# A change to a kernel

A Trainium2 kernel in raw Bass. Each change is traced through the code before it is run; then its result is given, and at the end why.

## The inputs

From the reference program:

~~~python
kernel_name = 'mk_adaln_attn_ffn_d1_seqx_r8_3f3c92'
~~~

The reference program's inputs, by name, type and shape:

~~~text
x: float32 [8, 128, 512]
itok_B_3_7: int32 [8]
itok_B_0_2: int32 [8]
L0_cond_weight: float32 [8, 512, 512]
L0_attn_Wq: float32 [512, 512]
L0_attn_Wk: float32 [512, 128]
L0_attn_Wv: float32 [512, 128]
L0_attn_Wo: float32 [512, 512]
L0_attn_cos: float32 [512, 16]
L0_attn_sin: float32 [512, 16]
L0_cond2_W: float32 [512, 512]
L0_cond2_lora_A: float32 [5, 512, 32]
L0_cond2_lora_B_w: float32 [512, 32]
L0_ffn_W_base: float32 [512, 512]
L0_ffn_b_base: float32 [512]
L0_ffn_W_router: float32 [8, 512]
L0_ffn_A: float32 [8, 16, 512]
L0_ffn_B: float32 [8, 512, 16]
~~~

## The kernel

This version passes the check below. Parts that the changes do not touch are left out, as marked.

~~~python
from contextlib import ExitStack
import concourse.bass as bass
from concourse import mybir
ALU = mybir.AluOpType
ACT = mybir.ActivationFunctionType
AX_X = mybir.AxisListType.X
AX_XY = mybir.AxisListType.XY
F32 = mybir.dt.float32
F32R = mybir.dt.float32r
U32 = mybir.dt.uint32
I32 = mybir.dt.int32
BF16 = mybir.dt.bfloat16
P = 128
MASKED = -3.0e38
def build_program(nc, x, x_t, cond_ids, lora_ids, cond_w_t, w_q, w_kv, w_o, cos, sin, w2, lora_a, lora_b,
                  base_t, base_bias, router_t, experts_a_t, experts_b, out):
    BATCH, T, D = x.shape
    assert T == P
    KT = D // P
    HD = cos.shape[1]
    KV = w_kv.shape[1] // 2
# ... lines 22 to 27 left out
    EXPERTS = router_t.shape[1]
    RANK = experts_a_t.shape[1] // EXPERTS
    LR = lora_a.shape[2]
    GATES = EXPERTS + EXPERTS * RANK
    NCOND, NLORA = cond_w_t.shape[0], lora_a.shape[0]
    QK = D + KV
    QKV = D + 2 * KV
    FFN = GATES + D
# ... lines 36 to 40 left out
    with ExitStack() as ctx:
        def sb(name, shape, dt=F32):
            return ctx.enter_context(nc.sbuf_tensor(name, shape, dt))
        def sem(name):
            return ctx.enter_context(nc.semaphore(name))
# ... lines 46 to 52 left out
        bank = [ctx.enter_context(nc.psum_tensor(f"bank{i}", [P, 512], F32)) for i in range(8)]
# ... lines 54 to 56 left out
        qkv_w = pair("qkv_w", [P, KT, QKV])
        fused_w = pair("fused_w", [P, KT, FFN])
        lora_g = sb("lora_g", [P, FFN], F32R)
        cond_raw = sb("cond_raw", [P, KT, D])
        cond_w = pair("cond_w", [P, KT, D])
# ... lines 62 to 64 left out
        shared = sb("shared", [P, 2 * KT * FFN], F32R)
        def part(at, size):
            return shared[:, at:at + KT * size].rearrange("p (k n) -> p k n", k=KT)
        ffn_w = Pair(part(0, FFN), part(KT * FFN, FFN))
# ... lines 69 to 71 left out
        w2_w = Pair(*(late[:, n * KT * D:(n + 1) * KT * D].rearrange("p (k n) -> p k n", k=KT) for n in range(2)))
# ... lines 73 to 77 left out
        low_t = late[:, 5 * D + 2 * P:5 * D + 3 * P]
        lora_b_raw = sb("lora_b_raw", [P, KT, LR])
# ... lines 80 to 85 stand in the diff
        later_b = sb("later_b", [P, PAIRS, P], BF16)
        ident_b = sb("ident_b", [P, P], BF16)
# ... lines 88 to 93 left out
        expert_no = sb("expert_no", [P, EXPERTS])
# ... lines 95 to 105 left out
        thrown = sb("thrown", [P, 2, PAIRS, 2, P])
        later = thrown[:, 0, :, 0, :]
# ... lines 108 to 119 stand in the diff
        gates = sb("gates", [P, GATES])
        top = sb("top", [P, 8])
# ... lines 122 to 129 left out
        pick = sb("pick", [P, 2, EXPERTS])
        gate = sb("gate", [P, EXPERTS])
        hidden = sb("hidden", [P, EXPERTS * RANK])
        out_sb = sb("out_sb", [P, D])
        ids_in, tables_in, bias_in = sem("ids_in"), sem("tables_in"), sem("bias_in")
# ... lines 135 to 141 stand in the diff
        qkv_hi, o_hi, w2_hi, ffn_hi, b_hi = sem("qkv_hi"), sem("o_hi"), sem("w2_hi"), sem("ffn_hi"), sem("b_hi")
        qkv_lo, o_lo, w2_lo, ffn_lo, b_lo = sem("qkv_lo"), sem("o_lo"), sem("w2_lo"), sem("ffn_lo"), sem("b_lo")
        lb_hi, lb_lo, fused, fused_hi, fused_lo = (sem("lb_hi"), sem("lb_lo"), sem("fused"), sem("fused_hi"),
                                                   sem("fused_lo"))
        cond_hi, cond_lo, cond_lo_first, xt_hi, xt_lo = (sem("cond_hi"), sem("cond_lo"), sem("cond_lo_first"),
                                                         sem("xt_hi"), sem("xt_lo"))
        a_hi, a_lo = sem("a_hi"), sem("a_lo")
        c_done, c_copied, ct_done, ct_hi, ct_lo = (sem("c_done"), sem("c_copied"), sem("ct_done"), sem("ct_hi"),
                                                   sem("ct_lo"))
        q_done, kv_done, rope_q, rope_k, qk_ready, v_ready = (sem("q_done"), sem("kv_done"), sem("rope_q"),
                                                              sem("rope_k"), sem("qk_ready"), sem("v_ready"))
        qkt_done, q_hi, q_lo, k_hi, k_lo = sem("qkt_done"), sem("q_hi"), sem("q_lo"), sem("k_hi"), sem("k_lo")
        scored, maxed, max_split, max_t, max_spread = (sem("scored"), sem("maxed"), sem("max_split"), sem("max_t"),
                                                       sem("max_spread"))
        scored_t, exped, ctx_done = sem("scored_t"), sem("exped"), sem("ctx_done")
        ctx_turned, inverted, ctx_scaled, ctx_normed, ctx_hi, ctx_lo = (
            sem("ctx_turned"), sem("inverted"), sem("ctx_scaled"), sem("ctx_normed"), sem("ctx_hi"), sem("ctx_lo"))
        attn_done, x1_ready, x1b_ready = sem("attn_done"), sem("x1_ready"), sem("x1b_ready")
        x1t_done, x1t_hi, x1t_lo = sem("x1t_done"), sem("x1t_hi"), sem("x1t_lo")
        low_done, low_hi, low_lo = sem("low_done"), sem("low_hi"), sem("low_lo")
        base_done = sem("base_done")
        gates_done, gating, top_exped, x_base_added, hidden_ready = (
            sem("gates_done"), sem("gating"), sem("top_exped"), sem("x_base_added"), sem("hidden_ready"))
        ht_done, ht_hi, ht_lo, ffn_done, out_ready = (sem("ht_done"), sem("ht_hi"), sem("ht_lo"), sem("ffn_done"),
                                                      sem("out_ready"))
# ... lines 167 to 173 left out
        fused_cols = (slice(0, HALF), slice(HALF, FFN))
        fused_ps = lambda n: (x_ps, c_ps)[n % 2][:, 0:HALF]
# ... lines 176 to 182 stand in the diff
        block = ctx.enter_context(nc.Block())
        @block.sync
        def _(sp):
            def load_condition(g):
                n = sp.value_load(ids[0:1, g:g + 1], min_val=0, max_val=NCOND - 1)
                if g == 1:
                    sp.wait_ge(cond_lo_first, KT)
                else:
                    sp.wait_ge(cond_lo, KT * (g - 1))
                sp.wait_ge(xt_lo, g)
                sp.dma_start(cond_raw[:, :, :],
                             cond_w_t[bass.ds(n, 1), :, :].rearrange("a (k p) o -> p (a k) o", p=P)
                             ).then_inc(cond_in, 16)
                sp.dma_start(xt_raw[:, :, :], x_t[g:g + 1, :, :].rearrange("a (k p) s -> p (a k) s", p=P)
                             ).then_inc(xt_in, 16)
            def load_batch(b):
                n = sp.value_load(ids[0:1, b + BATCH:b + BATCH + 1], min_val=0, max_val=NLORA - 1)
                if b > 0:
                    sp.wait_ge(a_lo, b)
                sp.dma_start(a_raw[:, :, :], lora_a[bass.ds(n, 1), :, :].rearrange("a (k p) r -> p (a k) r", p=P)
                             ).then_inc(a_in, 16)
                if b > 0:
                    sp.wait_ge(x1_ready, b)
                sp.dma_start(x_nat[:, :], x[b:b + 1, :, :].rearrange("a s d -> s (a d)")).then_inc(x_in, 16)
# ... lines 207 to 250 stand in the diff
                    load_batch(t)
            store(LAST - 2)
            load_batch(LAST)
            store(LAST - 1)
            store(LAST)
            sp.wait_ge(out_free, 16 * (BATCH + 1))
        @block.gpsimd
        def _(pool):
            def tables():
# ... lines 260 to 263 left out
                pool.affine_select(out=ident[:, :], in_=ident[:, :], compare_op=ALU.not_equal, fill=1.0, base=0,
                                   pattern=[[-1, P]], channel_multiplier=1).then_inc(tables_made, 1)
                pool.affine_select(out=causal[:, :], in_=causal[:, :], compare_op=ALU.is_ge, fill=MASKED,
                                   base=0, pattern=[[-1, P]], channel_multiplier=1).then_inc(tables_made, 1)
                for j in range(PAIRS):
                    pool.wait_ge(tables_made, 2 + j)
                    pool.affine_select(out=later[tile_rows(j), :, :], in_=later[tile_rows(j), :, :],
                                       compare_op=ALU.is_ge, fill=MASKED, base=0, pattern=[[-TILE, PAIRS], [1, P]],
                                       channel_multiplier=-1).then_inc(tables_made, 1)
                pool.wait_ge(tables_made, 2 + PAIRS)
# ... lines 274 to 280 left out
            def split_xt(g):
                pool.wait_ge(xt_hi, g + 1)
                pool.tensor_tensor(xt.lo[:, :, :], xt_raw[:, :, :], f32(xt.hi[:, :, :]), ALU.subtract
                                   ).then_inc(xt_lo, 1)
            def split_condition(g, k):
                pool.wait_ge(cond_hi, KT * g + k + 1)
                pool.tensor_tensor(cond_w.lo[:, k, :], cond_raw[:, k, :], f32(cond_w.hi[:, k, :]), ALU.subtract
                                   ).then_inc(cond_lo, 1)
            def split_output():
                for k in range(KT):
                    pool.wait_ge(o_hi, k + 1)
                    pool.tensor_tensor(o_w.lo[:, k, :], stage_b[:, k * D:(k + 1) * D], f32(o_w.hi[:, k, :]),
                                       ALU.subtract).then_inc(o_lo, 1)
            def split_a(b):
                pool.wait_ge(a_hi, b + 1)
                pool.tensor_tensor(lora_aw[:, :, LOW_A, :], a_raw[:, :, :], f32(lora_aw[:, :, 0, :]), ALU.subtract
                                   ).then_inc(a_lo, 1)
            def add_rotated(f, multiplied, at, w):
                pool.wait_ge(multiplied, f + 1)
                pool.tensor_tensor(qk[:, at:at + w], rope_a[:, at:at + w], rope_b[:, at:at + w], ALU.add
                                   ).then_inc(qk_ready, 1)
            def add_bias(r):
# ... lines 303 to 305 left out
                if r > 0:
                    pool.wait_ge(out_ready, r)
# ... lines 308 to 313 stand in the diff
                if t == 1:
                    split_output()
                if prep:
                    split_condition(g, 0)
                    split_condition(g, 1)
                if batch(r):
                    split_a(r)
                if prep:
                    split_condition(g, 2)
                if batch(f):
                    add_rotated(f, rope_k, D, KV)
                    add_rotated(f, rope_q, 0, D)
                if prep:
                    split_condition(g, 3)
                    split_xt(g)
                if batch(r):
                    add_bias(r)
            for r in (LAST - 1, LAST):
                split_a(r)
                add_bias(r)
        @block.scalar
        def _(act):
            def copy(out, in_, scale=1.0):
                return nc.scalar.activation(out, in_, ACT.Copy, scale=scale)
            def split_xt(g):
                act.wait_ge(xt_in, 16 * (g + 1))
                copy(flat(xt.hi), flat(xt_raw)).then_inc(xt_hi, 1)
            def split_condition(g, ks):
                for k in ks:
                    if g == 0:
                        act.wait_ge(cond_first_in[k], 16)
# ... lines 345 to 364 stand in the diff
                copy(to, fused_ps(n)).then_inc(fused_hi, 1)
            def split_output():
                act.wait_ge(o_in, 16)
                act.wait_ge(fused, FUSED)
                for k in range(KT):
                    copy(o_w.hi[:, k, :], stage_b[:, k * D:(k + 1) * D]).then_inc(o_hi, 1)
                act.wait_ge(b_in, 16)
                copy(moe_b.hi, stage_c[:, :]).then_inc(b_hi, 1)
            def split_a(b):
                act.wait_ge(a_in, 16 * (b + 1))
                copy(lora_aw[:, :, 0:LOW_A, :], a_raw[:, :, :].unsqueeze(2).broadcast_to([P, KT, LOW_A, LR])
                     ).then_inc(a_hi, 1)
# ... lines 377 to 379 left out
            def copy_c(f):
                act.wait_ge(c_done, f + 1)
                copy(turn[:, :], y_ps[:, :]).then_inc(c_copied, 1)
            def split_hidden(q):
                act.wait_ge(ht_done, q + 1)
                copy(hidden_t.hi, d_ps[:, SIDE]).then_inc(ht_hi, 1)
            def split_c(f):
                act.wait_ge(ct_done, f + 1)
                copy(flat(c_t.hi), y_ps[:, :]).then_inc(ct_hi, 1)
            def spread_maxima(t):
                if t > 0:
                    act.wait_ge(scored_t, 8 * t)
                act.wait_ge(max_t, t + 1)
                for p in range(PER):
                    last = copy(max_rows[:, p, :], max_ps(t)[:, SIDE], own_p[:, p:p + 1])
                last.then_inc(max_spread, 1)
            def split_context(r):
                act.wait_ge(ctx_normed, r + 1)
                copy(flat(ctx_t.hi), ctx_n[:, :]).then_inc(ctx_hi, 1)
            def copy_v(f):
                act.wait_ge(kv_done, f + 1)
                if f == 0:
                    act.wait_ge(zeroed, 9)
                v = d_ps[:, KV:2 * KV].rearrange("s (j e d) -> s j e d", e=2, d=HD)
                for e in range(2):
                    copy(v_ones[f % 2][e][:, :, 0, :], v[:, :, e, :]).then_inc(v_ready, 1)
            def split_qk(f):
                act.wait_ge(qkt_done, f + 1)
                if f == 0:
                    act.wait_ge(owns_made, 3)
                for e in range(2):
# ... lines 411 to 418 stand in the diff
                    act.wait_ge(scored_t, 8 * t + PAIRS * e + j + 1)
                    nc.scalar.activation(probs_t[e][j], s_ps[j][:, :], ACT.Exp).then_inc(exped, 1)
            def split_x1(r):
                act.wait_ge(x1t_done, r + 1)
                copy(flat(x1_t.hi), attn_ps(r)[:, :]).then_inc(x1t_hi, 1)
            def split_low(r):
# ... lines 425 to 432 stand in the diff
                if batch(q):
                    exp_top(q)
                if batch(f):
# ... lines 436 to 481 stand in the diff
                    split_a(t)
            exp_top(LAST - 2)
            spread_maxima(LAST)
            split_context(LAST - 1)
            exp_scores(LAST, 0)
            split_hidden(LAST - 2)
            exp_scores(LAST, 1)
# ... lines 489 to 491 left out
            split_a(LAST)
# ... lines 493 to 499 left out
        def _(dve):
            def low_of(lo, value, hi):
                return nc.vector.tensor_tensor(lo, value, f32(hi), ALU.subtract)
            def owns():
                dve.wait_ge(tables_made, 1)
# ... lines 505 to 513 left out
                    nc.vector.tensor_copy(pick_max[e][:, :], own_max[:, e:e + 1].broadcast_to([P, P])
                                          ).then_inc(owns_made, 1)
# ... lines 516 to 543 stand in the diff
                if n < 2:
                    rows = slice(LOW_B * LR, (LOW_B + 1) * LR)
                    low_of(lora_g[rows, cols], fused_ps(n)[rows, :], lora_g[rows, cols]).then_inc(fused_lo, 1)
                else:
                    low_of(fused_w.lo[:, n // 2 - 1, cols], fused_ps(n), fused_w.hi[:, n // 2 - 1, cols]
                           ).then_inc(fused_lo, 1)
            def split_experts():
                dve.wait_ge(b_hi, 1)
                low_of(moe_b.lo, stage_c[:, :], moe_b.hi).then_inc(b_lo, 1)
            def maxima(t, p):
                dve.wait_ge(scored, PER * t + (2 if p < 2 else PER))
                if t > 0 or p > 1:
                    dve.wait_ge(maxed, HEADS * t + 2 * PAIRS * (p - 1))
                nc.vector.memset(waited[0:1, p:p + 1], 0.0)
                for j in range(PAIRS):
                    for e in range(2):
                        at = (p % 2) * 2 * P + e * P
                        nc.vector.tensor_tensor_reduce(thrown[:, p % 2, j, e, :], s_ps[j][:, at:at + P], causal[:, :], -1.0,
                                                       -MASKED, ALU.add, ALU.min,
                                                       neg_max[:, j, 2 * p + e:2 * p + e + 1]).then_inc(maxed, 1)
            def split_maxima(t):
                if t > 0:
                    dve.wait_ge(max_t, t)
                dve.wait_ge(maxed, HEADS * (t + 1))
                nc.vector.tensor_copy(max_cols[:, :, 0, :].bitcast(F32R), neg_max[:, :, :]).then_inc(max_split, 1)
                dve.wait_ge(max_split, 2 * t + 1)
                nc.vector.tensor_tensor(max_cols[:, :, 1, :], neg_max[:, :, :], max_cols[:, :, 0, :], ALU.subtract
                                        ).then_inc(max_split, 1)
# ... lines 572 to 592 left out
            def split_context(r):
                dve.wait_ge(ctx_hi, r + 1)
                low_of(flat(ctx_t.lo), ctx_n[:, :], flat(ctx_t.hi)).then_inc(ctx_lo, 1)
            def split_c(f):
                dve.wait_ge(ct_hi, f + 1)
                low_of(flat(c_t.lo), y_ps[:, :], flat(c_t.hi)).then_inc(ct_lo, 1)
# ... lines 599 to 608 left out
            def rotate_q(f):
                dve.wait_ge(q_done, f + 1)
                if f == 0:
                    dve.wait_ge(sin_signed, 1)
                else:
                    dve.wait_ge(qkt_done, f)
                rotate(f, y_ps, 0, D // HD).then_inc(rope_q, 1)
            def rotate_k(f):
                dve.wait_ge(v_ready, 2 * (f + 1))
                if f == 0:
                    dve.wait_ge(sin_signed, 1)
                else:
                    dve.wait_ge(qkt_done, f)
                rotate(f, d_ps, D, GROUPS).then_inc(rope_k, 1)
            def split_k(f):
                dve.wait_ge(k_hi, 2 * (f + 1))
                for e in range(2):
                    nc.vector.scalar_tensor_tensor(k_pad[f % 2].lo[:, e, :], d_ps[:, SIDE], own_e[:, e:e + 1],
                                                   f32(k_pad[f % 2].hi[:, e, :]), ALU.mult, ALU.subtract
                                                   ).then_inc(k_lo, 1)
            def split_q(f):
                dve.wait_ge(q_hi, f + 1)
                nc.vector.scalar_tensor_tensor(flat(q_t[f % 2].lo), y_ps[:, :], SCORE_SCALE,
                                               f32(flat(q_t[f % 2].hi)), ALU.mult, ALU.subtract).then_inc(q_lo, 1)
# ... lines 633 to 638 left out
            def split_x1(r):
                dve.wait_ge(x1t_hi, r + 1)
                low_of(flat(x1_t.lo), attn_ps(r)[:, :], flat(x1_t.hi)).then_inc(x1t_lo, 1)
# ... lines 642 to 646 left out
            def choose_experts(q):
                n = 6 * q
                dve.wait_ge(gates_done, q + 1)
                nc.vector.tensor_copy(gates[:, :], left_ps(q)[:, 0:GATES]).then_inc(gating, 1)
# ... lines 651 to 653 left out
                nc.vector.max(top[:, :], gates[:, 0:EXPERTS]).then_inc(gating, 1)
# ... lines 655 to 657 left out
                nc.vector.max_index(top_at[:, :], top[:, :], gates[:, 0:EXPERTS]).then_inc(gating, 1)
# ... lines 659 to 664 left out
            def gate_hidden(q):
# ... lines 666 to 682 left out
                nc.vector.tensor_tensor(hidden[:, :].rearrange("s (e n) -> s e n", n=RANK),
                                        gates[:, EXPERTS:GATES].rearrange("s (e n) -> s e n", n=RANK),
                                        gate[:, :].unsqueeze(2).broadcast_to([P, EXPERTS, RANK]), ALU.mult
                                        ).then_inc(hidden_ready, 1)
            def split_hidden(q):
                dve.wait_ge(ht_hi, q + 1)
                low_of(hidden_t.lo, d_ps[:, SIDE], hidden_t.hi).then_inc(ht_lo, 1)
            def add_out(q):
                dve.wait_ge(ffn_done, q + 1)
                dve.wait_ge(x_base_added, q + 1)
                dve.wait_ge(out_free, 16 * (q + 1))
                nc.vector.tensor_tensor(out_sb[:, LEFT:], right_ps(q)[:, 0:HALF], x1_bias[:, LEFT:], ALU.add)
# ... lines 695 to 728 stand in the diff
                    turn_context(r, 1)
                if batch(t):
                    maxima(t, 3)
                if batch(t):
                    split_maxima(t)
                if batch(r):
                    scale_context(r, 1)
# ... lines 736 to 752 stand in the diff
                    split_k(f)
                if batch(r):
# ... lines 755 to 768 stand in the diff
            add_x_base(LAST - 2)
            maxima(LAST, 0)
            maxima(LAST, 1)
            turn_context(LAST - 1, 0)
            scale_context(LAST - 1, 0)
            maxima(LAST, 2)
            maxima(LAST, 3)
            split_maxima(LAST)
# ... lines 777 to 807 left out
        def _(pe):
# ... lines 809 to 821 left out
            passes = lambda a, b: ((a.hi, b.hi), (a.hi, b.lo), (a.lo, b.hi))
            def score(t, p):
# ... lines 824 to 830 left out
                at = (p % 2) * 2 * P
                for n, (query, key) in enumerate(passes(q_t[t % 2], k_pad[t % 2])):
                    for j in range(PAIRS):
                        mm = nc.tensor.matmul(s_ps[j][:, at:at + 2 * P], query[tile_rows(j), p, :],
                                              key[tile_rows(j), :, :], start=(n == 0), stop=(n == 2))
                mm.then_inc(scored, 1)
# ... lines 837 to 843 stand in the diff
                                    ).then_inc(max_t, 1)
            def score_t(t, e):
# ... lines 846 to 860 left out
                if e == 0:
                    pe.wait_ge(max_spread, t + 1)
# ... lines 863 to 865 left out
            def context(r, e):
                if e == 0:
# ... lines 868 to 870 left out
                    elif r == LAST - 1:
                        pe.wait_ge(q_lo, BATCH)
# ... lines 873 to 884 left out
            def condition(f):
# ... lines 886 to 889 left out
                for k in range(KT):
                    if f == 0:
                        pe.wait_ge(cond_lo_first, k + 1)
# ... lines 893 to 899 left out
            def transpose_c(f):
                pe.wait_ge(c_copied, f + 1)
                if f == 0:
                    pe.wait_ge(tables_made, 1)
                transposes(y_ps, turn).then_inc(ct_done, 1)
            def project_q(f):
                pe.wait_ge(ct_lo, f + 1)
                if f == 0:
                    pe.wait_ge(qkv_lo, KT)
                with_high(y_ps[:, :], c_t, qkv_w, slice(0, D))
                with_low(y_ps[:, :], c_t, qkv_w, slice(0, D)).then_inc(q_done, 1)
            def project_kv(f):
                if f > 1:
                    pe.wait_ge(ctx_turned, 2 * (f - 1))
                with_high(d_ps[:, 0:2 * KV], c_t, qkv_w, slice(D, QKV))
                with_low(d_ps[:, 0:2 * KV], c_t, qkv_w, slice(D, QKV)).then_inc(kv_done, 1)
            def transpose_qk(f):
                pe.wait_ge(qk_ready, 2 * (f + 1))
                nc.tensor.transpose(d_ps[:, SIDE], qk[:, D:QK], ident[:, :])
                transposes(y_ps, qk).then_inc(qkt_done, 1)
            def project_out(r):
                pe.wait_ge(o_lo, KT)
                pe.wait_ge(ctx_hi, r + 1)
                if r == LAST:
                    pe.wait_ge(exped, 8 * BATCH)
# ... lines 925 to 949 left out
            def project_ffn(r, n, to, part=slice(0, HALF)):
                cols = slice(n * HALF + part.start, n * HALF + part.stop)
                if r == 0:
                    pe.wait_ge(fused_lo, FUSED)
# ... lines 954 to 961 left out
            def transpose_hidden(q):
                pe.wait_ge(hidden_ready, 6 * (q + 1))
                if q == LAST - 2:
                    pe.wait_ge(max_spread, BATCH)
                nc.tensor.transpose(d_ps[:, SIDE], hidden[:, :], ident[:, :]).then_inc(ht_done, 1)
            def finish_ffn(q):
                pe.wait_ge(b_lo, 1)
                pe.wait_ge(ht_hi, q + 1)
                for to, cols, first in ((right_ps(q)[:, 0:HALF], slice(LEFT, D), False),
                                        (right_ps(q)[:, HALF:D], slice(0, LEFT), True)):
                    nc.tensor.matmul(to, hidden_t.hi, moe_b.hi[:, cols], start=first, stop=False)
                    nc.tensor.matmul(to, hidden_t.hi, moe_b.lo[:, cols], start=False, stop=False)
                    if not first:
                        pe.wait_ge(ht_lo, q + 1)
                    mm = nc.tensor.matmul(to, hidden_t.lo, moe_b.hi[:, cols], start=False, stop=True)
                mm.then_inc(ffn_done, 1)
            def fuse(n):
                if n == 0:
                    pe.wait_ge(lb_lo, 1)
                if n == 2:
# ... lines 982 to 989 stand in the diff
                        pe.wait_ge(ffn_lo, k + 1)
                    if n < 2:
                        hi, lo = (w[:, k, :, :].rearrange("p a r -> p (a r)") for w in (lora_bw.hi, lora_bw.lo))
                    else:
                        rows = slice((n // 2 - 1) * P, n // 2 * P)
                        hi, lo = w2_w.hi[:, k, rows], w2_w.lo[:, k, rows]
                    nc.tensor.matmul(fused_ps(n), hi, ffn_w.hi[:, k, cols], start=(k == 0), stop=False)
                    nc.tensor.matmul(fused_ps(n), hi, ffn_w.lo[:, k, cols], start=False, stop=False)
                    mm = nc.tensor.matmul(fused_ps(n), lo, ffn_w.hi[:, k, cols], start=False, stop=(k == KT - 1))
                mm.then_inc(fused, 1)
# ... lines 1000 to 1014 stand in the diff
                    context(r, 0)
                if batch(q):
# ... lines 1017 to 1064 stand in the diff
                    project_ffn(r, 1, right_ps(r))
            context(LAST - 1, 0)
            context(LAST - 1, 1)
            keep_busy(6)
            score(LAST, 2)
            score(LAST, 3)
# ... lines 1071 to 1073 left out
            score_t(LAST, 0)
            project_out(LAST - 1)
            transpose_hidden(LAST - 2)
            score_t(LAST, 1)
# ... lines 1078 to 1091 left out
            project_ffn(LAST, 0, left_ps(LAST), slice(0, GATES)).then_inc(gates_done, 1)
            project_ffn(LAST, 0, base_ps(LAST), slice(GATES, HALF)).then_inc(base_done, 1)
# ... lines 1094 to 1096 left out
def kernel(x, itok_B_3_7, itok_B_0_2, L0_cond_weight, L0_attn_Wq, L0_attn_Wk, L0_attn_Wv, L0_attn_Wo, L0_attn_cos,
# ... lines 1098 to 1104 left out
    D = a["x"].shape[2]
    HD = a["L0_attn_cos"].shape[1]
    KV = a["L0_attn_Wk"].shape[1]
# ... lines 1108 to 1136 left out
~~~

## The check

Each version is built for the chip and then run in the instruction-level simulator with its race detector on. The run must end, and the outputs must be finite and agree with the reference within bounds. A version can fail by a data race, a semaphore race, a deadlock, NaN or inf, wrong values, a read of memory that it has not written, or a refusal by the build. The simulator fills memory that was never written with NaN and refuses most reads of bytes that still belong to an earlier tile.

## Change 1, to the kernel above

~~~diff
--- before.py
+++ after.py
@@ -80,6 +80,7 @@
         lora_bw = pair("lora_bw", [P, KT, P // LR, LR])
         stage_a = sb("stage_a", [P, KT * QKV])
         stage_b = sb("stage_b", [P, KT * D])
+        stage_d = sb("stage_d", [P, KT * FFN])
         stage_c = sb("stage_c", [P, D])
         ident = sb("ident", [P, P])
         causal = sb("causal", [P, P])
@@ -108,12 +109,12 @@
         neg_max = sb("neg_max", [P, PAIRS, 2 * PER])
         max_cols = sb("max_cols", [P, PAIRS, 4, 2 * PER])
         max_rows = sb("max_rows", [P, PER, P], F32R)
-        probs_e = [stage_a, sb("probs_1", [P, KT * D])]
+        probs_e = [stage_a, stage_d]
         probs_t = [[t[:, j * D:(j + 1) * D] for j in range(PAIRS)] for t in probs_e]
         turned = [sb(f"turned{e}", [P, D // TILE, 2, HD]) for e in range(2)]
         inv_sum = sb("inv_sum", [P, 2, D // TILE])
         scaled = sb("scaled", [P, D // TILE, 2, HD])
-        ctx_n = sb("ctx_n", [P, D])
+        ctx_n = stage_d[:, KT * D:KT * D + D]
         x_nat = sb("x_nat", [P, D])
         x1 = sb("x1", [P, D])
         x1_bias = sb("x1_bias", [P, D])
@@ -135,7 +136,9 @@
         cond_in, xt_in, x_in, a_in = sem("cond_in"), sem("xt_in"), sem("x_in"), sem("a_in")
         qkv_in = [sem(f"qkv_in{k}") for k in range(KT)]
         cond_first_in = [sem(f"cond_first_in{k}") for k in range(KT)]
-        o_in, w2_in, ffn_in, b_in, lb_in = sem("o_in"), sem("w2_in"), sem("ffn_in"), sem("b_in"), sem("lb_in")
+        w2_in = [sem(f"w2_in{k}") for k in range(KT)]
+        base_in = [sem(f"base_in{k}") for k in range(KT)]
+        o_in, ffn_in, b_in, lb_in = sem("o_in"), sem("ffn_in"), sem("b_in"), sem("lb_in")
         out_free = sem("out_free")
         zeroed, tables_made, owns_made, sin_signed = (sem("zeroed"), sem("tables_made"), sem("owns_made"),
                                                       sem("sin_signed"))
@@ -176,7 +179,7 @@
         four_times = lambda t: t[:, :, :].unsqueeze(2).broadcast_to([P, KT, P // LR, LR])
         f32 = lambda ap: ap.bitcast(F32)
         flat = lambda t: t[:, :, :].rearrange("p a b -> p (a b)")
-        ROUNDS = range(-1, BATCH - 1)
+        ROUNDS = range(1, BATCH - 1)
         LAST = BATCH - 1
         batch = lambda b: 0 <= b < BATCH
         tile_rows = lambda j: slice(j * TILE, (j + 1) * TILE)
@@ -207,44 +210,46 @@
             def store(q):
                 sp.wait_ge(out_ready, q + 1)
                 sp.dma_start(out[q:q + 1, :, :].rearrange("a s d -> s (a d)"), out_sb[:, :]).then_inc(out_free, 16)
+            stage_qkv = stage_a[:, :].rearrange("p (k n) -> p k n", k=KT)
+            stage_ffn = stage_d[:, :].rearrange("p (k n) -> p k n", k=KT)
             def first_loads():
                 sp.dma_start(ids[0:1, 0:BATCH], cond_ids.rearrange("(a n) -> a n", a=1)).then_inc(ids_in, 16)
                 sp.dma_start(ids[0:1, BATCH:2 * BATCH], lora_ids.rearrange("(a n) -> a n", a=1)).then_inc(ids_in, 16)
                 sp.dma_start(xt_raw[:, :, :], x_t[0:1, :, :].rearrange("a (k p) s -> p (a k) s", p=P)
                              ).then_inc(xt_in, 16)
-                stage_qkv = stage_a[:, :].rearrange("p (k n) -> p k n", k=KT)
-                for k in range(KT):
-                    sp.dma_start(stage_qkv[:, k, D:QKV], w_kv[k * P:(k + 1) * P, :]).then_inc(qkv_in[k], 16)
+                sp.dma_start(lora_b_raw[:, :, :], lora_b.rearrange("(k p) r -> p k r", p=P)).then_inc(lb_in, 16)
+                for src, at in ((router_t, 0), (experts_a_t, EXPERTS)):
+                    sp.dma_start(stage_ffn[:, :, at:at + src.shape[1]], src.rearrange("(k p) n -> p k n", p=P)
+                                 ).then_inc(ffn_in, 16)
                 sp.wait_ge(ids_in, 32)
                 n = sp.value_load(ids[0:1, 0:1], min_val=0, max_val=NCOND - 1)
                 for k in range(KT):
                     sp.dma_start(cond_raw[:, k:k + 1, :], cond_w_t[bass.ds(n, 1), k * P:(k + 1) * P, :]
                                  .rearrange("a p o -> p a o")).then_inc(cond_first_in[k], 16)
                 for k in range(KT):
+                    sp.dma_start(stage_ffn[:, k, GATES:FFN], base_t[k * P:(k + 1) * P, :]).then_inc(base_in[k], 16)
+                for k in range(KT):
+                    sp.dma_start(stage_b[:, k * D:(k + 1) * D], w2[k * P:(k + 1) * P, :]).then_inc(w2_in[k], 16)
+                for k in range(KT):
+                    sp.dma_start(stage_qkv[:, k, D:QKV], w_kv[k * P:(k + 1) * P, :]).then_inc(qkv_in[k], 16)
                     sp.dma_start(stage_qkv[:, k, 0:D], w_q[k * P:(k + 1) * P, :]).then_inc(qkv_in[k], 16)
                 sp.dma_start(rope_cos[:, :], cos[0:P, :]).then_inc(tables_in, 16)
                 sp.dma_start(rope_sin[:, :], sin[0:P, :]).then_inc(tables_in, 16)
-                for k in range(KT):
-                    sp.dma_start(stage_b[:, k * D:(k + 1) * D], w2[k * P:(k + 1) * P, :]).then_inc(w2_in, 16)
-                sp.dma_start(lora_b_raw[:, :, :], lora_b.rearrange("(k p) r -> p k r", p=P)).then_inc(lb_in, 16)
             def later_weights():
-                sp.wait_ge(qkv_lo, KT)
-                stage_ffn = stage_a[:, 0:KT * FFN].rearrange("p (k n) -> p k n", k=KT)
-                for src, at in ((router_t, 0), (experts_a_t, EXPERTS), (base_t, GATES)):
-                    sp.dma_start(stage_ffn[:, :, at:at + src.shape[1]], src.rearrange("(k p) n -> p k n", p=P)
-                                 ).then_inc(ffn_in, 16)
                 sp.dma_start(bias_row[:, :], base_bias.partition_broadcast(P)).then_inc(bias_in, 16)
                 sp.dma_start(stage_c[:, :], experts_b).then_inc(b_in, 16)
                 sp.wait_ge(w2_lo, KT)
                 sp.dma_start(stage_b[:, :].rearrange("p (k n) -> p k n", k=KT),
                              w_o.rearrange("(k p) n -> p k n", p=P)).then_inc(o_in, 16)
             first_loads()
+            load_condition(1)
+            later_weights()
+            load_condition(2)
+            load_batch(0)
             for t in ROUNDS:
                 f, q, g = t + 1, t - 2, t + 2
                 if batch(f) and batch(g):
                     load_condition(g)
-                if t == -1:
-                    later_weights()
                 if batch(q):
                     store(q)
                 if batch(t):
@@ -308,6 +313,14 @@
                 pool.tensor_tensor(x1_bias[:, :], x1[:, :], bias_row[:, :], ALU.add).then_inc(x1b_ready, 1)
             tables()
             split_xt(0)
+            for f in range(2):
+                split_condition(f + 1, 0)
+                split_condition(f + 1, 1)
+                split_condition(f + 1, 2)
+                add_rotated(f, rope_k, D, KV)
+                add_rotated(f, rope_q, 0, D)
+                split_condition(f + 1, 3)
+                split_xt(f + 1)
             for t in ROUNDS:
                 f, r, g = t + 1, t - 1, t + 2
                 prep = batch(f) and batch(g)
@@ -345,20 +358,19 @@
                     else:
                         act.wait_ge(cond_in, 16 * g)
                     copy(cond_w.hi[:, k, :], cond_raw[:, k, :]).then_inc(cond_hi, 1)
-            def split_qkv():
-                for k in range(KT):
-                    act.wait_ge(qkv_in[k], 32)
-                    copy(qkv_w.hi[:, k, :], stage_a[:, k * QKV:(k + 1) * QKV]).then_inc(qkv_hi, 1)
-            def split_second():
-                act.wait_ge(w2_in, 16 * KT)
-                for k in range(KT):
-                    copy(w2_w.hi[:, k, :], stage_b[:, k * D:(k + 1) * D]).then_inc(w2_hi, 1)
+            def split_qkv(k):
+                act.wait_ge(qkv_in[k], 32)
+                copy(qkv_w.hi[:, k, :], stage_a[:, k * QKV:(k + 1) * QKV]).then_inc(qkv_hi, 1)
+            def split_rank():
                 act.wait_ge(lb_in, 16)
                 copy(lora_bw.hi[:, :, :, :], four_times(lora_b_raw)).then_inc(lb_hi, 1)
-            def split_ffn():
-                act.wait_ge(ffn_in, 48)
-                for k in range(KT):
-                    copy(ffn_w.hi[:, k, :], stage_a[:, k * FFN:(k + 1) * FFN]).then_inc(ffn_hi, 1)
+            def split_second(k):
+                act.wait_ge(w2_in[k], 16)
+                copy(w2_w.hi[:, k, :], stage_b[:, k * D:(k + 1) * D]).then_inc(w2_hi, 1)
+            def split_ffn(k):
+                act.wait_ge(ffn_in, 32)
+                act.wait_ge(base_in[k], 16)
+                copy(ffn_w.hi[:, k, :], stage_d[:, k * FFN:(k + 1) * FFN]).then_inc(ffn_hi, 1)
             def split_fused(n):
                 act.wait_ge(fused, n + 1)
                 to = lora_g[:, fused_cols[n % 2]] if n < 2 else fused_w.hi[:, n // 2 - 1, fused_cols[n % 2]]
@@ -411,8 +423,8 @@
                     copy(k_pad[f % 2].hi[:, e, :], d_ps[:, SIDE], own_e[:, e:e + 1]).then_inc(k_hi, 1)
                 copy(flat(q_t[f % 2].hi), y_ps[:, :], SCORE_SCALE).then_inc(q_hi, 1)
             def exp_scores(t, e):
-                if t == 0 and e == 0:
-                    act.wait_ge(ffn_lo, KT)
+                if t == 0:
+                    act.wait_ge((qkv_lo, ffn_lo)[e], KT)
                 if t > 0:
                     act.wait_ge(ctx_done, 2 * t - 1 + e)
                 for j in range(PAIRS):
@@ -425,8 +437,48 @@
                 act.wait_ge(low_done, r + 1)
                 copy(low_t, d_ps[:, 0:P], LORA_SCALE).then_inc(low_hi, 1)
             split_xt(0)
+            split_rank()
             split_condition(0, range(KT))
-            split_qkv()
+            split_ffn(0)
+            split_ffn(1)
+            copy_c(0)
+            split_ffn(2)
+            split_ffn(3)
+            split_c(0)
+            split_second(0)
+            split_second(1)
+            split_second(2)
+            split_second(3)
+            split_fused(0)
+            split_fused(1)
+            split_qkv(0)
+            split_fused(2)
+            split_qkv(1)
+            split_qkv(2)
+            split_qkv(3)
+            split_fused(3)
+            split_condition(1, range(2))
+            split_fused(4)
+            split_condition(1, range(2, KT))
+            copy_v(0)
+            split_fused(5)
+            split_xt(1)
+            split_qk(0)
+            split_fused(6)
+            copy_c(1)
+            split_fused(7)
+            split_c(1)
+            split_fused(8)
+            split_condition(2, range(KT))
+            split_xt(2)
+            split_fused(9)
+            copy_v(1)
+            spread_maxima(0)
+            exp_scores(0, 0)
+            split_qk(1)
+            split_output()
+            exp_scores(0, 1)
+            split_a(0)
             for t in ROUNDS:
                 f, r, q, g = t + 1, t - 1, t - 2, t + 2
                 prep = batch(f) and batch(g)
@@ -436,46 +488,25 @@
                     copy_c(f)
                 if batch(q):
                     split_hidden(q)
-                if t == 0:
-                    split_fused(0)
                 if batch(f):
                     split_c(f)
-                if t == -1:
-                    split_second()
                 if prep:
                     split_condition(g, range(KT))
                     split_xt(g)
-                if t == 0:
-                    split_fused(1)
-                    split_fused(2)
-                    split_fused(3)
                 if batch(f):
                     copy_v(f)
                 if batch(t):
                     spread_maxima(t)
                 if batch(r):
                     split_context(r)
-                if t == -1:
-                    split_ffn()
-                if t == 0:
-                    split_fused(4)
                 if batch(t):
                     exp_scores(t, 0)
-                if t == 0:
-                    split_fused(5)
                 if batch(f):
                     split_qk(f)
                 if batch(r):
                     split_x1(r)
-                if t == 0:
-                    split_fused(6)
-                    split_fused(7)
                 if batch(t):
                     exp_scores(t, 1)
-                if t == 0:
-                    split_fused(8)
-                    split_fused(9)
-                    split_output()
                 if batch(r):
                     split_low(r)
                 if batch(t):
@@ -516,28 +547,25 @@
                 dve.wait_ge(tables_made, 2 + PAIRS)
                 nc.vector.tensor_copy(ident_b[:, :], ident[:, :]).then_inc(owns_made, 1)
                 nc.vector.tensor_copy(later_b[:, :, :], later[:, :, :]).then_inc(owns_made, 1)
-            def split_first():
-                for k in range(KT):
-                    dve.wait_ge(cond_hi, k + 1)
-                    low_of(cond_w.lo[:, k, :], cond_raw[:, k, :], cond_w.hi[:, k, :]).then_inc(cond_lo_first, 1)
-                for k in range(KT):
-                    dve.wait_ge(qkv_hi, k + 1)
-                    low_of(qkv_w.lo[:, k, :], stage_a[:, k * QKV:(k + 1) * QKV], qkv_w.hi[:, k, :]
-                           ).then_inc(qkv_lo, 1)
+            def split_condition(k):
+                dve.wait_ge(cond_hi, k + 1)
+                low_of(cond_w.lo[:, k, :], cond_raw[:, k, :], cond_w.hi[:, k, :]).then_inc(cond_lo_first, 1)
+            def split_qkv(k):
+                dve.wait_ge(qkv_hi, k + 1)
+                low_of(qkv_w.lo[:, k, :], stage_a[:, k * QKV:(k + 1) * QKV], qkv_w.hi[:, k, :]).then_inc(qkv_lo, 1)
+            def sign_sin():
                 dve.wait_ge(tables_in, 32)
                 nc.vector.tensor_scalar(rope_sin[:, 0:HD // 2], rope_sin[:, 0:HD // 2], -1.0, None, ALU.mult
                                         ).then_inc(sin_signed, 1)
-            def split_second():
-                for k in range(KT):
-                    dve.wait_ge(w2_hi, k + 1)
-                    low_of(w2_w.lo[:, k, :], stage_b[:, k * D:(k + 1) * D], w2_w.hi[:, k, :]).then_inc(w2_lo, 1)
+            def split_rank():
                 dve.wait_ge(lb_hi, 1)
                 low_of(lora_bw.lo[:, :, :, :], four_times(lora_b_raw), lora_bw.hi[:, :, :, :]).then_inc(lb_lo, 1)
-            def split_ffn():
-                for k in range(KT):
-                    dve.wait_ge(ffn_hi, k + 1)
-                    low_of(ffn_w.lo[:, k, :], stage_a[:, k * FFN:(k + 1) * FFN], ffn_w.hi[:, k, :]
-                           ).then_inc(ffn_lo, 1)
+            def split_second(k):
+                dve.wait_ge(w2_hi, k + 1)
+                low_of(w2_w.lo[:, k, :], stage_b[:, k * D:(k + 1) * D], w2_w.hi[:, k, :]).then_inc(w2_lo, 1)
+            def split_ffn(k):
+                dve.wait_ge(ffn_hi, k + 1)
+                low_of(ffn_w.lo[:, k, :], stage_d[:, k * FFN:(k + 1) * FFN], ffn_w.hi[:, k, :]).then_inc(ffn_lo, 1)
             def split_fused(n):
                 dve.wait_ge(fused_hi, n + 1)
                 cols = fused_cols[n % 2]
@@ -695,34 +723,64 @@
                 nc.vector.tensor_tensor(out_sb[:, 0:LEFT], right_ps(q)[:, HALF:D], x1_bias[:, 0:LEFT], ALU.add
                                         ).then_inc(out_ready, 1)
             owns()
-            split_first()
+            for k in range(KT):
+                split_condition(k)
+            split_rank()
+            for k in range(KT):
+                split_ffn(k)
+            split_c(0)
+            for k in range(KT):
+                split_second(k)
+            split_fused(0)
+            split_fused(1)
+            split_qkv(0)
+            split_fused(2)
+            split_qkv(1)
+            split_qkv(2)
+            split_qkv(3)
+            sign_sin()
+            split_fused(3)
+            split_fused(4)
+            rotate_k(0)
+            rotate_q(0)
+            split_fused(5)
+            split_k(0)
+            split_q(0)
+            split_fused(6)
+            dve.wait_ge(tables_made, 2)
+            maxima(0, 0)
+            maxima(0, 1)
+            split_fused(7)
+            split_c(1)
+            split_fused(8)
+            maxima(0, 2)
+            maxima(0, 3)
+            split_maxima(0)
+            split_fused(9)
+            rotate_k(1)
+            rotate_q(1)
+            split_k(1)
+            split_q(1)
+            split_experts()
             for t in ROUNDS:
                 f, r, q = t + 1, t - 1, t - 2
                 if batch(q):
                     choose_experts(q)
                     add_x_base(q)
                 if batch(t):
-                    if t == 0:
-                        dve.wait_ge(tables_made, 2)
                     maxima(t, 0)
                 if batch(q):
                     gate_hidden(q)
                 if batch(t):
                     maxima(t, 1)
-                if t == 0:
-                    split_fused(0)
                 if batch(q):
                     split_hidden(q)
                 if batch(r):
                     turn_context(r, 0)
                 if batch(f):
                     split_c(f)
-                if t == 0:
-                    split_fused(1)
                 if batch(r):
                     scale_context(r, 0)
-                if t == -1:
-                    split_second()
                 if batch(t):
                     maxima(t, 2)
                 if batch(r):
@@ -736,17 +794,11 @@
                     turn_back(r)
                 if batch(q):
                     add_out(q)
-                if t == 0:
-                    split_fused(2)
-                    split_fused(3)
                 if batch(f):
                     rotate_k(f)
                     rotate_q(f)
                 if batch(r):
                     split_context(r)
-                if t == 0:
-                    split_fused(4)
-                    split_fused(5)
                 if batch(r):
                     add_x(r)
                 if batch(f):
@@ -755,14 +807,6 @@
                     split_x1(r)
                 if batch(f):
                     split_q(f)
-                if t == -1:
-                    split_ffn()
-                if t == 0:
-                    split_fused(6)
-                    split_fused(7)
-                    split_fused(8)
-                    split_fused(9)
-                    split_experts()
                 if batch(r):
                     split_low(r)
             choose_experts(LAST - 2)
@@ -837,7 +881,7 @@
             def transpose_maxima(t):
                 pe.wait_ge(max_split, 2 * (t + 1))
                 if t == 0:
-                    pe.wait_ge(fused_lo, 4)
+                    pe.wait_ge(fused_lo, 9)
                 if 0 < t < LAST:
                     pe.wait_ge(ctx_turned, 2 * t - 1)
                 nc.tensor.transpose(max_ps(t)[:, SIDE], max_cols[:, :, :, :].rearrange("t j i h -> t (j i h)"), ident[:, :]
@@ -982,8 +1026,6 @@
                     pe.wait_ge(w2_lo, KT)
                 if n >= 2:
                     pe.wait_ge(fused_lo, n - 1)
-                if n == 5:
-                    pe.wait_ge(max_spread, 1)
                 cols = fused_cols[n % 2]
                 for k in range(KT):
                     if n == 0:
@@ -1000,15 +1042,39 @@
             def keep_busy(n):
                 for _ in range(n):
                     nc.tensor.matmul(d_ps[:, 0:D - P], ident_b[:, :], later_b[:, 0:PAIRS - 1, :], start=True, stop=True)
+            condition(0)
+            fuse(0)
+            transpose_c(0)
+            fuse(1)
+            fuse(2)
+            fuse(3)
+            project_q(0)
+            project_kv(0)
+            fuse(4)
+            fuse(5)
+            transpose_qk(0)
+            fuse(6)
+            score(0, 0)
+            score(0, 1)
+            condition(1)
+            fuse(7)
+            transpose_c(1)
+            score(0, 2)
+            score(0, 3)
+            fuse(8)
+            project_q(1)
+            project_kv(1)
+            fuse(9)
+            transpose_maxima(0)
+            score_t(0, 0)
+            transpose_qk(1)
+            score_t(0, 1)
+            score(1, 0)
+            score(1, 1)
             for t in ROUNDS:
                 f, r, q = t + 1, t - 1, t - 2
-                if t == 0:
-                    score(t, 0)
-                    score(t, 1)
                 if batch(f):
                     condition(f)
-                if t == 0:
-                    fuse(0)
                 if batch(r):
                     if t == 1:
                         pe.wait_ge(fused_lo, FUSED)
@@ -1017,48 +1083,32 @@
                     transpose_hidden(q)
                 if batch(f):
                     transpose_c(f)
-                if t == 0:
-                    fuse(1)
                 if batch(t):
                     score(t, 2)
                     score(t, 3)
-                if t == 0:
-                    fuse(2)
                 if batch(q):
                     finish_ffn(q)
                 if batch(r):
                     context(r, 1)
                 if batch(f):
                     project_q(f)
-                if t == 0:
-                    fuse(3)
                 if batch(f):
                     project_kv(f)
-                if t == 0:
-                    fuse(4)
                 if batch(t):
                     transpose_maxima(t)
                     score_t(t, 0)
-                if t == 0:
-                    fuse(5)
                 if batch(r):
                     project_out(r)
                 if batch(f):
                     transpose_qk(f)
-                if t == 0:
-                    fuse(6)
-                    fuse(7)
                 if batch(r):
                     transpose_x1(r)
                 if batch(t):
                     score_t(t, 1)
-                if t == 0:
-                    fuse(8)
-                    fuse(9)
                 if batch(r):
                     project_low(r)
                     project_ffn(r, 0, left_ps(r)).then_inc(gates_done, 1)
-                if t >= 0 and batch(f):
+                if batch(f):
                     score(f, 0)
                     score(f, 1)
                 if batch(r) and f < LAST:
~~~

### Trace

1. The hunks, in order:
 - `stage_d` is added, [P, KT*FFN].
 - `probs_e[1]` moves to `stage_d`, and `ctx_n` becomes `stage_d[:, KT*D:KT*D+D]`.
 - `w2_in` becomes per-k semaphores, and `base_in` is new.
 - `ROUNDS` now starts at 1.
 - SP loads are reordered; rounds -1 and 0 are unrolled.
 - Pool gets a two-trip prologue.
 - ACT helpers take k, there is a new prologue, and `exp_scores` waits change.
 - DVE likewise.
 - PE `transpose_maxima` waits `fused_lo` 9 instead of 4.
 - `fuse(5)` loses `max_spread` 1.
 - PE gets a new prologue, and the t == 0 branches go.

2. Is `stage_d` large enough for `ctx_n`? KT*FFN = KT*D + KT*GATES, so KT*GATES >= D is needed. With D = KT*128, that is GATES >= 128. `hidden` has EXPERTS*RANK columns, is transposed by a 128-wide identity into `SIDE` and used against `stage_c` of 128 rows, so EXPERTS*RANK is 128 and GATES exceeds it. The slice fits.

3. Are the staging bytes free when reused? `exp_scores(0, 0)` writes `stage_a` after `qkv_lo` >= KT. `exp_scores(0, 1)` writes `stage_d` after `ffn_lo` >= KT, by `(qkv_lo, ffn_lo)[e]`. `split_ffn(k)` on ACT reads `stage_d` before `ffn_hi`, and the DVE read precedes `ffn_lo`. `ctx_n` is written in round 1 for r = 0, from context results that depend on `exped`. That closes it. The `w_o` load into `stage_b` still waits `w2_lo` KT.

4. DMA counts: `ffn_in` gets two loads, 32, and the wait is 32. `base_in[k]` is 16 and `w2_in[k]` 16. `qkv_in[k]` gets two loads, and its wait is 32. Each wait asks for the full count, which is what the Trainium skill's DMA page requires for landed data.

5. SP order: `load_condition(1)` waits `cond_lo_first` 4 and `xt_lo` 1. `later_weights` waits `w2_lo` 4. `load_condition(2)` waits `cond_lo` 4 and `xt_lo` 2. None of these producers needs anything SP issues later: trip f = 0 of Pool needs `cond_hi` 8 from ACT `split_condition(1, ...)`, and rope from `rotate_k(0)`, whose inputs are already loaded. `load_batch(0)` moves ahead of the loop, and the loop begins with `load_batch(1)`. ACT has `split_a(0)` before its loop and Pool does `split_a(0)` at r = 0. The counts agree.

6. Can the prologues lock? PE `fuse(4)` needs `fused_lo` 3; DVE reaches `split_fused(2)` after `split_qkv(0)`. `project_q(0)` needs `qkv_lo` 4, which DVE gives before `split_fused(3)`; ACT `split_qkv(3)` precedes its `split_fused(3)`. `copy_v(0)` needs `kv_done` 1, and PE issues `project_kv(0)` before `fuse(4)`. `fuse(5)` needs `fused_lo` 4. DVE `rotate_k(0)` sits after `split_fused(4)`, and ACT's `copy_v(0)` follows its own `split_fused(4)`. `fuse(7)` needs 6, `fuse(8)` 7, `fuse(9)` 8. DVE `split_fused(8)` precedes the `maxima(0, 2)` pair, whose scores PE issued before `fuse(8)`. No cycle appears in the printed waits.

7. Is `xt.hi` or `cond_w.hi` rewritten too soon? ACT `split_condition(1, ...)` and `split_xt(1)` come after `copy_c(0)`, which waits `c_done` 1. The g = 2 splits come after `copy_c(1)`. Ordered.

8. Which bank is `max_ps(0)`? Its definition is in the left-out lines 167 to 173, so the passing code's order must tell. `fused_ps` is `(x_ps, c_ps)[n % 2]`. In the old PE order, round 0 ran `fuse(4)`, `transpose_maxima(0)`, `fuse(5)`. The old ACT order put `spread_maxima(0)` before `split_fused(4)`. If `max_ps(0)` were `x_ps`, the transpose would have overwritten the unread result of `fuse(4)`, so it is not `x_ps`. The old wait `fused_lo` 4 means fuses 0 to 3 are drained, of which number 3 is the last in `c_ps`. The removed `if n == 5: pe.wait_ge(max_spread, 1)` guarded the next writer of `c_ps`, number 5. Both waits have a purpose precisely if `max_ps(0)` is in `c_ps`.

9. Removing the `n == 5` wait: `fuse(5)` now runs before `transpose_maxima(0)`, and no later fuse follows that transpose. Its removal is harmless.

10. Is `fused_lo` 9 enough in the new order? PE runs `fuse(9)`, then `transpose_maxima(0)`. 9 % 2 = 1, so `fuse(9)` leaves its result in `c_ps`. `fused_lo` 9 is reached when `split_fused(0)` to `split_fused(8)` have finished; number 8 is in `x_ps`. Draining `c_ps` after `fuse(9)` needs count 10. So another wait would have to order the readers.

11. The other wait is `max_split` 2. On DVE the order is `split_fused(8)`, `maxima(0, 2)`, `maxima(0, 3)`, `split_maxima(0)`, `split_fused(9)`. So `max_split` 2 arrives before DVE's read `low_of(..., fused_ps(n), ...)` for n = 9. On ACT, `split_fused(9)` waits only `fused` 10, set by PE immediately before the transpose. Nothing in `transpose_maxima` waits for `fused_hi` 10 or `fused_lo` 10.

12. Consequence: with `fused_lo` at 9 and `max_split` at 2, the PE transpose writes `c_ps[:, SIDE]` while ACT's copy and DVE's subtract of `c_ps[:, 0:HALF]` are unordered with it. Even where columns differ, the Trainium skill's PSUM page states that a TensorE write against another engine's read on one bank and quadrant is a collision. Could `max_split` be late enough in practice? Even so, DVE's `split_fused(9)` is after `split_maxima(0)` in its own queue, so no edge exists from it to the transpose on any schedule.

13. Later users of the bank: context at t = 1 waits `fused_lo` FUSED, which is a full drain. The defect stays with the prologue's transpose.

14. Weighing: staging reuse, counts and prologue order close. The wait of 9 leaves `fuse(9)`'s bank unread when the transpose writes it. Overwritten columns could also give wrong values, but the unordered access would be reported first. The remaining doubt is the unprinted `max_ps`, which step 8 places in `c_ps` from two waits. The forecast is a data race on that PSUM bank.

Verdict before the run: it fails with a data race (chance of passing: 10 in 100).

### Result

The version failed with a data race.

~~~text
PsumBankConflict: PSUM bank conflict (core 0): Activation READ(bank4) and the earlier PE WRITE(bank4) both use PSUM bank 4, partitions 0-31, and nothing orders them: the earlier instruction is PE instruction #254 and engine Activation is only synchronized with PE instructions through #253.
Prior Instruction I-2466 :  PE Matmult wait:S[fused_lo]>=9 out=[dt.float32@bank4_set+384:[[512, 128], [1, 128]]] in=[dt.float32@ident_set:[[128, 128], [1, 128]], dt.float32@max_cols_set:[[128, 128], [1, 128]]] start_tensor_calc=True stop_tensor_calc=True is_transpose=True tile_size=(128, 128) tile_position=(0, 0)  update:S[max_t]++1
Current Instruction I-666 : ACT Activation wait:S[fused]>=10 out=[dt.float32r@fused_w_hi_set+2268:[[2592, 128], [1, 324]]] in=[dt.float32@bank4_set:[[512, 128], [1, 324]], 0, 1, 0] func=ActivationFunctionType.Copy  update:S[fused_hi]++1
~~~

## Trying a fix

Step 10 found it. PE #254 is the transpose into bank4+384, gated by `fused_lo` 9. Offset 2268 = 3 * 648 + 324 identifies I-666 as ACT's copy for n = 9. Count 10 supplies both that copy and DVE's subtraction after it.

~~~diff
--- before.py
+++ after.py
@@ -882,5 +882,5 @@
                 pe.wait_ge(max_split, 2 * (t + 1))
                 if t == 0:
-                    pe.wait_ge(fused_lo, 9)
+                    pe.wait_ge(fused_lo, FUSED)
                 if 0 < t < LAST:
                     pe.wait_ge(ctx_turned, 2 * t - 1)
~~~

The tenth `fused_lo` follows DVE's read, which waits for ACT's tenth `fused_hi`, so both readers of the bank precede the transpose. The added risk is a lock, but `fuse(9)` is issued earlier on PE, ACT has `split_fused(9)` before `spread_maxima(0)`, and DVE has it before `rotate_k(1)`; no circle appears. What remains is a second hazard behind the first, in left-out waits or aliases that the new prologue order may have unsettled. Chance of passing: 85 in 100.

The patched version passed the check.

The run confirms the step from 9 to `FUSED`. It does not show that no smaller ordering would do, and the patched version was not run on a chip. The patch cures the fault. The overlap that it takes away, of `split_fused(9)` on ACT and DVE with `transpose_maxima(0)`, is the fault itself. The definition of `FUSED` is left out; the ten calls of `split_fused` and the pass make it 10. By the printed lines, ACT's `split_fused(9)` placed after `spread_maxima(0)`, as `split_fused(4)` stood in the passing kernel, would put both readers after the transpose instead; that was not run.

## Why change 1 failed

The PSUM page of the Trainium skill gives the rule: two engines in one bank and quadrant at once collide, disjoint columns included.

In the passing kernel `fuse(4)` came just before the transpose, so `fused_lo` 4 covered fuse 3, the last then in `c_ps`.

On a chip the overlap could raise `PSUM_COLLISION` and corrupt the read, by the same page; not run.

The trace in hindsight. The forecast was right. Steps 10 and 11 decided it. Step 8 inferred the bank of `max_ps(0)` from two waits because its definition is left out; bank 4 in both instructions settles that.

Step 14 is false in "Overwritten columns could also give wrong values": the transpose covers columns 384 to 511 and the copy reads 0 to 323, so no column is overwritten.

Step 5 is false in "the loop begins with `load_batch(1)`": `load_condition(g)`, under its `if`, stands first in the body, though `load_batch(1)` is the loop's first batch load.

Step 8 is false in "the transpose would have overwritten the unread result of `fuse(4)`": the fuses fill columns 0 to 323 and the transpose 384 to 511, so that argument does not exclude `x_ps`, though the bank the step arrives at is right. None of these slips changes the finding, and the patched version passes with the count that step 10 asks for.

To carry over. When a reordering moves more producers ahead of a write to a shared PSUM bank, recount that write's wait against the last producer now left in the bank, here by its parity, even where the columns are disjoint. Where the columns are disjoint, an order that puts the readers after the write serves as well.
